# A change to a kernel

A Trainium2 kernel in raw Bass. Each change is traced through the code before it is run; then its result is given, and at the end why.

## The inputs

The reference program's inputs, by name, type and shape:

~~~text
x: float32 [1024, 512]
src: int32 [16384]
dst: int32 [16384]
L0_gnn_W: float32 [512, 512]
L0_gnn_b: float32 [512]
L0_ffn_router_w: float32 [512, 8]
L0_ffn_router_b: float32 [8]
L0_ffn_w1: float32 [8, 512, 1024]
L0_ffn_b1: float32 [8, 1024]
L0_ffn_wg: float32 [8, 1024, 1024]
L0_ffn_bg: float32 [8, 1024]
L0_ffn_wv: float32 [8, 1024, 1024]
L0_ffn_bv: float32 [8, 1024]
L0_ffn_w2: float32 [8, 1024, 512]
L0_ffn_b2: float32 [8, 512]
L1_gnn_wc: float32 [512, 512]
L1_gnn_wn: float32 [512, 512]
L1_gnn_bias: float32 [512]
L1_ffn_Wr: float32 [512, 8]
L1_ffn_br: float32 [8]
L1_ffn_W1: float32 [8, 512, 256]
L1_ffn_W2: float32 [8, 512, 256]
L1_ffn_W3: float32 [8, 256, 512]
~~~

## The kernel

This version passes the check below. Parts that the changes do not touch are left out, as marked.

~~~python
import concourse.bass as bass
from concourse import mybir
from contextlib import ExitStack
def gnn_moe_two_layer_kernel(
    nc, x, src, dst, gnn0_w, gnn0_b, router0_w, router0_b, w1, b1, wg, bg, wv, bv, w2, b2,
    wc, wn, gnn1_b, router1_w, router1_b, e1_w1, e1_w2, e1_w3, out,
):
    f32, bf16, f16, i32 = mybir.dt.float32, mybir.dt.bfloat16, mybir.dt.float16, mybir.dt.int32
    ALU = mybir.AluOpType
    ACT = mybir.ActivationFunctionType
    AX = mybir.AxisListType.X
    ds = bass.ds
# ... lines 13 to 22 left out
    H1 = e1_w1.shape[2]
    HK1 = H1 // P
# ... lines 25 to 33 left out
    UPP, DOWNP = W1P + WGP, WVP + W2P
    EP = UPP + DOWNP
    RING = 6
    ctx = ExitStack()
    with ctx:
# ... lines 39 to 52 left out
        U = sb("U", [P, (2 * UPP + DOWNP) * PIECE + SPARE])
# ... lines 54 to 84 left out
        def load_up(eng, q, g, e):
            blocks = sorted(up_group(q, g))
            w, first = (w1, blocks[0] - W1_AT[q]) if g == 0 else (wg, blocks[0] - WG_AT[q])
            part = w[ds(e, 1), first * P:(first + len(blocks)) * P, :].rearrange("a (k p) c -> p (a k) c", p=P)
# ... lines 89 to 98 left out
        w2_flat = U[:, place(DOWN + WVP):place(DOWN + DOWNP)]
# ... lines 100 to 127 left out
        before = sb("before", [P, E, E])
# ... lines 129 to 159 left out
        PS = ctx.enter_context(nc.psum_tensor("PS", [P, 8, HALF], f32))
# ... lines 161 to 169 left out
        ring_in = [sem(f"ring_in{i}") for i in range(RING)]
# ... lines 171 to 182 left out
        with nc.Block() as block:
# ... lines 184 to 258 left out
            def _(dve):
# ... lines 260 to 286 left out
                for t in range(NT):
                    first = dve.value_load(etab[0:1, t:t + 1], min_val=0, max_val=NG - 1)
                    n = dve.value_load(etab[0:1, NT + t:NT + t + 1], min_val=1, max_val=NG)
                    with dve.Fori(0, n) as j:
# ... lines 291 to 294 left out
                        for c in range(CG):
                            nc.vector.tensor_scalar(oh_dst[:, ds(buf, 1), c, :],
                                                    iota_h[:, t * P:(t + 1) * P].rearrange("p (a n) -> p a n", a=1),
                                                    edges_T[:, 1, c, ds(k, 1)], None, ALU.is_equal)
                            last = nc.vector.tensor_scalar(oh_src[:, ds(buf, 1), c, :],
                                                           iota_h[:, :].rearrange("p (a n) -> p a n", a=1),
                                                           edges_T[:, 0, c, ds(k, 1)], None, ALU.is_equal)
                        last.then_inc(oh_ready[t], 1)
            @block.tensor
            def _(pe):
# ... lines 305 to 318 left out
                for t in range(NT):
# ... lines 320 to 326 left out
                    with pe.Fori(0, n) as j:
                        pe.wait_ge(oh_ready[t], j + 1)
                        buf = pe.snap(j % NOH)
                        for c in range(CG):
                            for b in range(2):
                                last = nc.tensor.matmul(acc[b], oh_dst[:, ds(buf, 1), c, :],
                                                        oh_src[:, ds(buf, 1), c, b * HALF:(b + 1) * HALF], start=False,
# ... lines 334 to 558 left out
        def load_down(eng, e, i):
            w, rows, first = (wv, P, i) if i < WVP else (w2, 2 * P, i - WVP)
            part = w[ds(e, 1), first * rows:(first + 1) * rows, :].rearrange("a (k p) c -> p (a k) c", p=P)
            to = ring[i % RING].rearrange("p (k c) -> p k c", k=rows // P)
            eng.dma_start(to, part).then_inc(ring_in[i % RING], 16)
# ... lines 564 to 570 left out
        def high_of_down(act, e, pieces):
            for i in pieces:
                act.wait_ge(ring_in[i % RING], e * (DOWNP // RING * 16) + 16 * (i // RING + 1))
                split_high(ring[i % RING], DOWN + i)
        def low_of_down(dve, e, pieces):
            for i in pieces:
                dve.wait_ge(hi_done, e * EP + (UPP + i + 1))
                split_low(ring[i % RING], DOWN + i)
        def high_of_up(act, e, q, g):
            act.wait_ge(up_in[g], e * 16 + 32)
            for n, block in enumerate(up_group(1 - q, g)):
                act.wait_ge(lo_done, e * EP + (UPP + DOWNP + g * (UPP // 3) + n - 1))
                split_high(raw_piece(1 - q, block), block)
        def low_of_up(dve, e, q, g):
            for n, block in enumerate(up_group(1 - q, g)):
                dve.wait_ge(hi_done, e * EP + (UPP + DOWNP + g * (UPP // 3) + n + 1))
                dve.wait_ge(lo_done, e * EP + (UPP + DOWNP + g * (UPP // 3) + n))
                split_low(raw_piece(1 - q, block), block)
        with nc.Block() as block:
            r0 = route[0]
            @block.sync
            def _(sp):
# ... lines 593 to 598 left out
                for i in range(RING):
# ... lines 600 to 611 left out
                nc.vector.tensor_tensor(rt[:, 1], rt[:, 0], spread(sm[:, 0, :], P, NT, E), ALU.subtract).then_inc(r0.exp_in, 1)
                dve.wait_ge(r0.exp_out, 1)
                own(nc.vector.tensor_reduce(sm[:, 2, :], rt[:, 2], AX, ALU.add))
                own(nc.vector.reciprocal(sm[:, 3, :], sm[:, 2, :]))
                own(nc.vector.tensor_tensor(rt[:, 0], rt[:, 2], spread(sm[:, 3, :], P, NT, E), ALU.mult))
                top_two(own)
                nc.vector.tensor_copy(gate[:, :, :], topv[:, :, :])
                nc.vector.tensor_tensor(oh_b[:, :, :], rt[:, 1], rt[:, 2], ALU.add).then_inc(r0.mask_ready, 1)
                slot_tables(own, dve, r0, rtab, [rt[:, 1], rt[:, 2]])
                packed, field = sm[0:1, 0, 0:E], sm[0:1, 2, 0:E]
                own(nc.vector.scalar_tensor_tensor(packed, nexp[0:1, 1, :], 16.0, nexp[0:1, 0, :], ALU.mult, ALU.add))
                for latest in (1, 2, NT):
                    own(nc.vector.tensor_scalar(field, nexp[0:1, 0, :], -1.0, float(latest), ALU.add, ALU.min))
                    own(nc.vector.tensor_scalar(field[:, E - 1:E], nexp[0:1, 0, E - 1:E], 0.0, 15.0, ALU.mult, ALU.add))
                    own(nc.vector.scalar_tensor_tensor(packed, packed, 16.0, field, ALU.mult, ALU.add))
                own(nc.vector.tensor_copy(plan[0:1, :], packed))
                for i in range(UPP):
                    dve.wait_ge(hi_done, i + 1)
                    if i > 0:
                        dve.wait_ge(lo_done, i)
                    split_low(raw_piece(0, UP0 + i), UP0 + i)
            @block.scalar
            def _(act):
                norm_std(act, r0)
                xnt_copies(act, r0, XNT)
                act.wait_ge(r0.exp_in, 1)
                nc.scalar.activation(rt[:, 2], rt[:, 1], ACT.Exp).then_inc(r0.exp_out, 1)
                for g in range(3):
                    act.wait_ge(up_in[g], 32 if g < 2 else 16)
                    for i in up_group(0, g):
                        if i >= UP0 + 2:
                            act.wait_ge(lo_done, i - UP0 - 1)
                        split_high(raw_piece(0, i), i)
            @block.tensor
            def _(pe):
                pe.wait_ge(r_in, 64)
                transposes_and_logits(pe, r0, XNT, rw_sb)
                positions(pe, r0)
            @block.gpsimd
            def _(pool):
                scatter(pool, r0, slots0_x, 2)
        (h_ps, xtr_ps, xT_high, xT_ready, h_biased, hT_high, hT_ready, g_ps, v_ps, g_biased, silu_done, v_ready,
         gated_ready, gtr_ps, gT_high, gT_ready, y_ps, y_free, y_sb, y_stored, xg_in) = (
            sem(n) for n in "h_ps xtr_ps xT_high xT_ready h_biased hT_high hT_ready g_ps v_ps g_biased silu_done "
                            "v_ready gated_ready gtr_ps gT_high gT_ready y_ps y_free y_sb y_stored xg_in".split())
        all_stored, counts_in = sem("all_stored"), sem("counts_in")
        y_filled = sem("y_filled")
        def slots_of(eng, tab, e):
            n = eng.value_load(tab[0:1, ds(e, 1)], min_val=1, max_val=NT)
            base = eng.value_load(tab[0:1, ds(E + e, 1)], min_val=0, max_val=SLOTS0 - 3)
            return n, base
        def plan_of(eng, e):
            word = eng.value_load(plan[0:1, ds(e, 1)], min_val=0, max_val=SLOTS0 << 16)
            def field(shift, low, high):
                return nc.s_assert_within(eng.snap((word >> shift) & 15) if shift < 16 else eng.snap(word >> shift), low, high,
                                          skip_runtime_bounds_check_because="route0 packs it so")
            n, base, last = field(12, 1, NT), field(16, 0, SLOTS0 - 3), field(0, 0, 15)
            return n, base, (eng.snap(last & 8), field(8, 0, 15), field(4, 0, 15), last)
        def bank_blocks(bank):
            return PS[:, bank, :].rearrange("p (k t) -> p k t", k=HALF // P)
        with nc.Block() as block:
            @block.sync
            def _(sp):
                def down_pieces(e, pieces):
                    for i in pieces:
                        before_it = i - RING + 1 if i >= RING else i - RING + 1 + DOWNP - EP
                        sp.wait_ge(lo_done, e * EP + (UPP + before_it))
                        load_down(sp, e, i)
                sp.wait_ge(xg_in, 16)
                down_pieces(0, range(RING, DOWNP))
                load_up(sp, 1, 2, 1)
                total = sp.value_load(rtab[0:1, 2 * E:2 * E + 1], min_val=E, max_val=SLOTS0 - 2)
                with sp.Fori(0, total) as s:
                    sp.sem_inc(y_filled, 16)
                with sp.Fori(total, SLOTS0) as s:
                    sp.dma_start(slots0_y[ds(s * P, P), :], slots0_x[ds(s * P, P), :]).then_inc(y_filled, 16)
                sp.wait_ge(y_filled, SLOTS0 * 16)
                def load_expert(e, q, done):
                    down_pieces(e, range(RING))
                    sp.wait_ge(g_biased, done * 2)
                    sp.dma_start(bg_bc, bg[ds(e, 1), :].broadcast_to([P, H])).then_inc(bias_in, 16)
                    sp.wait_ge(v_ready, done * 2)
                    sp.dma_start(bv_bc, bv[ds(e, 1), :].broadcast_to([P, H])).then_inc(bias_in, 16)
                    down_pieces(e, range(RING, DOWNP))
                    if q is not None:
                        load_up(sp, 1 - q, 0, e + 1)
                    sp.wait_ge(y_sb, done)
                    sp.dma_start(b2_bc, b2[ds(e, 1), :].broadcast_to([P, D])).then_inc(b2_in, 16)
                    if q is not None:
                        for g in (1, 2):
                            load_up(sp, 1 - q, g, e + 1)
                with sp.Fori(0, (E - 2) // 2) as pair:
                    for q in (1, 0):
                        e = pair * 2 + (2 - q)
                        done = sp.value_load(rtab[0:1, ds(E + e, 1)], min_val=1, max_val=SLOTS0 - 2)
                        load_expert(e, q, done)
                done = sp.value_load(rtab[0:1, 2 * E - 1:2 * E], min_val=1, max_val=SLOTS0 - 2)
                load_expert(E - 1, None, done)
                sp.wait_ge(v_ps, done * 2)
                sp.dma_start(CAB, counts_d.rearrange("m t p s -> p (m t) s")).then_inc(counts_in, 16)
                sp.wait_ge(lo_done, UPP + EP * (E - 1) + DOWNP)
                sp.dma_start(X[:, :, :], x_saved.rearrange("(i p) d -> p i d", p=P)).then_inc(x_moved, 16)
            @block.gpsimd
            def _(pool):
                total = pool.value_load(rtab[0:1, 2 * E:2 * E + 1], min_val=E, max_val=SLOTS0 - 2)
                pool.dma_start(x_slot, slots0_x[0:P, :]).then_inc(xg_in, 16)
                with pool.Fori(1, total + 2) as s:
                    pool.wait_ge(xtr_ps, s)
                    pool.dma_start(x_slot, slots0_x[ds(s * P, P), :]).then_inc(xg_in, 16)
            @block.tensor
            def _(pe):
                def x_transposes():
                    for k in range(DK):
                        last = nc.tensor.transpose(PS[:, 7, k * P:(k + 1) * P], x_slot[:, k * P:(k + 1) * P], ident[:, :])
                    last.then_inc(xtr_ps, 1)
                def product(out, pairs, start, stop):
                    for n, (left, right) in enumerate(pairs):
                        for a, b in ((0, 0), (0, 1), (1, 0)):
                            last = nc.tensor.matmul(out, left(a), right(b), start=(start and n == 0 and a + b == 0),
                                                    stop=(stop and n == len(pairs) - 1 and a == 1))
                    return last
                def gate_or_value(first, n, bank, done, halfway=None):
                    pairs = [(lambda a, k=k: hT[:, a, k, :],
                              lambda b, k=k: half(first + k, b, range(n * HALF, (n + 1) * HALF))) for k in range(HK)]
                    product(PS[:, bank, :], pairs[:HK // 2], True, False)
                    if halfway is not None:
                        halfway()
                    product(PS[:, bank, :], pairs[HK // 2:], False, True).then_inc(done, 1)
                def gated_transposes(n):
                    for k in range(4):
                        at = n * HALF + k * P
                        last = nc.tensor.transpose(PS[:, 2 * n, k * P:(k + 1) * P], gated[:, at:at + P], ident[:, :])
                    last.then_inc(gtr_ps, 1)
                def hidden(q, s):
                    pe.wait_ge(xT_ready, s + 1)
                    for m in range(HK):
                        last = product(PS[:, m // 4, (m % 4) * P:(m % 4 + 1) * P], [
                            (lambda a, k=k: half(W1_AT[q] + k, a, range(m * P, (m + 1) * P)),
                             lambda b, k=k: xT[:, b, k, :]) for k in range(DK)], True, True)
                        if m % 4 == 3:
                            last.then_inc(h_ps, 1)
                pe.wait_ge(xg_in, 16)
                x_transposes()
                pe.wait_ge(lo_done, W1P)
                hidden(0, 0)
                pe.wait_ge(xg_in, 32)
                x_transposes()
                with pe.Fori(0, E // 2) as pair:
                    for q in range(2):
                        e = pair * 2 + q
                        n, base, (_, _, _, last_slot) = plan_of(pe, e)
                        with pe.Fori(0, n) as j:
                            s = base + j
                            pe.wait_ge(hT_ready, s * 2 + 2)
                            pe.wait_ge(lo_done, e * EP + UPP)
                            gate_or_value(WG_AT[q], 0, 2, g_ps)
                            gate_or_value(WG_AT[q], 1, 3, g_ps)
                            pe.wait_ge(lo_done, e * EP + UPP + WVP)
                            gate_or_value(DOWN, 0, 4, v_ps)
                            def first_transposes():
                                pe.wait_ge(gated_ready, s * 2 + 1)
                                gated_transposes(0)
                            gate_or_value(DOWN, 1, 5, v_ps, first_transposes)
                            pe.wait_ge(gT_ready, s * 2 + 1)
                            with pe.If(j < last_slot):
                                hidden(q, s + 1)
                            with pe.If(j == last_slot):
                                pe.wait_ge(lo_done, e * EP + EP + W1P)
                                hidden(1 - q, s + 1)
# ... lines 781 to 786 left out
                            for h in range(2):
                                if h == 1:
                                    pe.wait_ge(gT_ready, s * 2 + 2)
                                last = product(PS[:, 6, :], [
# ... lines 791 to 795 left out
            def _(dve):
# ... lines 797 to 800 left out
                def hidden_whole(e, s):
                    for h in range(2):
                        dve.wait_ge(h_ps, s * 2 + 1 + h)
                        bias = b1T[:, ds(e * HK + h * 4, 4)].rearrange("p (k a) -> p k a", a=1)
# ... lines 805 to 824 left out
                with dve.Fori(0, E // 2) as pair:
                    for q in range(2):
                        e = pair * 2 + q
                        n, base, times = plan_of(dve, e)
                        def split_ahead(g):
                            with dve.If(j == times[g]):
                                low_of_up(dve, e, q, g)
                        def gated_half(s, h):
                            cols = slice(h * HALF, (h + 1) * HALF)
                            dve.wait_ge(v_ps, s * 2 + 1 + h)
                            nc.vector.scalar_tensor_tensor(PS[:, 4 + h, :], PS[:, 4 + h, :], 1.0 / (W_UP * H_UP),
                                                           bv_bc[:, cols], ALU.mult, ALU.add).then_inc(v_ready, 1)
                            dve.wait_ge(v_ready, s * 2 + 1 + h)
                            dve.wait_ge(silu_done, s * 2 + 1 + h)
                            nc.vector.tensor_tensor(gated[:, cols], gated[:, cols], PS[:, 4 + h, :],
                                                    ALU.mult).then_inc(gated_ready, 1)
                        with dve.Fori(0, n) as j:
                            s = base + j
                            with dve.If(j < 1):
                                low_of_down(dve, e, range(WVP, DOWNP))
                            dve.wait_ge(bias_in, e * 32 + 32)
                            for h in range(2):
                                cols = slice(h * HALF, (h + 1) * HALF)
                                dve.wait_ge(g_ps, s * 2 + 1 + h)
                                nc.vector.scalar_tensor_tensor(gated[:, cols], PS[:, 2 + h, :], 1.0 / (W_UP * H_UP),
                                                               bg_bc[:, cols], ALU.mult, ALU.add).then_inc(g_biased, 1)
                            split_ahead(0)
                            gated_half(s, 0)
                            low_of_gated(s, 0)
                            split_ahead(1)
                            gated_half(s, 1)
                            split_ahead(2)
                            with dve.If(j == times[3]):
                                hidden_whole(nc.s_assert_within(
                                    e + 1, 1, E - 1, skip_runtime_bounds_check_because="not for the last expert"), s + 1)
                            with dve.If(j < times[3]):
                                hidden_whole(e, s + 1)
                            low_of_hidden(s + 1)
                            low_of_gated(s, 1)
                            low_of_x(s + 2)
                            with dve.If(j == times[3]):
                                low_of_down(dve, e + 1, range(WVP))
                            dve.wait_ge(y_ps, s + 1)
                            dve.wait_ge(y_stored, s * 16 + 16)
                            dve.wait_ge(b2_in, e * 16 + 16)
                            nc.vector.scalar_tensor_tensor(y_slot, PS[:, 6, :], 1.0 / (W_UP * G_UP), b2_bc, ALU.mult,
                                                           ALU.add).then_inc(y_sb, 1)
                            dve.wait_ge(y_sb, s + 1)
                            dve.sem_inc(y_free, 1)
            @block.scalar
            def _(act):
                def high_of_x():
                    nc.scalar.activation(xT[:, 0, :, :], PS[:, 7, :].rearrange("p (k t) -> p k t", k=DK),
                                         ACT.Copy, scale=SPLIT).then_inc(xT_high, 1)
                nc.scalar.activation(sm[:, 7, 0:1], eps_t[:, 0:1], ACT.Silu)
                act.sem_inc(y_stored, 16)
                act.wait_ge(xtr_ps, 1)
                high_of_x()
                def high_of_hidden(s):
                    for h in range(2):
                        act.wait_ge(h_biased, s * 2 + 1 + h)
                        k = slice(4 * h, 4 * h + 4)
                        nc.scalar.activation(hT[:, 0, k, :], bank_blocks(h), ACT.Copy).then_inc(hT_high, 1)
                def high_of_gated(s, h):
                    act.wait_ge(gtr_ps, s * 2 + 1 + h)
                    k = slice(4 * h, 4 * h + 4)
                    nc.scalar.activation(gT[:, 0, k, :], PS[:, 2 * h, :].rearrange("p (k t) -> p k t", k=4),
                                         ACT.Copy, scale=G_UP).then_inc(gT_high, 1)
                high_of_hidden(0)
                act.wait_ge(xtr_ps, 2)
                high_of_x()
                high_of_down(act, 0, range(WVP))
                with act.Fori(0, E // 2) as pair:
                    for q in range(2):
                        e = pair * 2 + q
                        n, base, times = plan_of(act, e)
                        def split_ahead(g):
                            with act.If(j == times[g]):
                                high_of_up(act, e, q, g)
                        with act.Fori(0, n) as j:
                            s = nc.s_assert_within(base + j, 0, SLOTS0 - 3,
                                                   skip_runtime_bounds_check_because="the slots in use are fewer")
                            with act.If(j < 1):
                                high_of_down(act, e, range(WVP, DOWNP))
                            split_ahead(0)
                            for h in range(2):
# ... lines 911 to 918 stand in the diff
                            act.wait_ge(xtr_ps, s + 3)
                            high_of_x()
                            with act.If(j == times[3]):
                                high_of_down(act, e + 1, range(WVP))
                            act.wait_ge(y_sb, s + 1)
                            act.dma_start(slots0_y[ds(s * P, P), :], y_slot).then_inc(y_stored, 16)
                total = act.value_load(rtab[0:1, 2 * E:2 * E + 1], min_val=E, max_val=SLOTS0 - 2)
                act.wait_ge(y_stored, total * 16 + 16)
                act.sem_inc(all_stored, 1)
        w1_flat = U[:, place(DOWN):place(DOWN) + 2 * NT * D]
        picked = w1_flat.rearrange("p (i k d) -> p i k d", i=NT, k=2)
        XNT1 = w1_flat[:, 0:NT * D].rearrange("p (i k t) -> p i k t", i=NT, k=DK)
        XNT2 = U[:, place(DOWN) + 2 * NT * D:place(DOWN) + 3 * NT * D].rearrange("p (i k t) -> p i k t", i=NT, k=DK)
        XA1 = half_flat[:, 2 * NT * T:2 * NT * T + NT * D].rearrange("p (i d) -> p i d", i=NT)
        XB1 = half_flat[:, 2 * NT * T + NT * D:2 * NT * T + 2 * NT * D].rearrange("p (i d) -> p i d", i=NT)
        W12 = U[:, 0:E * DK * 2 * H1].rearrange("p (e k h) -> p e k h", e=E, k=DK)
        W3 = U[:, E * DK * 2 * H1:E * (DK * 2 * H1 + HK1 * D)].rearrange("p (e k d) -> p e k d", e=E, k=HK1)
        wc_sb = region(4096, DK, D)
        wn_sb = region(6144, DK, D)
        bias1_bc = region(8192, D)
        picked_in = [sem(f"picked_in{i}") for i in range(NT)]
        gnn1_in, mix1_in = (sem(n) for n in "gnn1_in mix1_in".split())
        indeg_ps, ut_ps, ut_sb, out1_ps, out1_done = (
            sem(n) for n in "indeg_ps ut_ps ut_sb out1_ps out1_done".split())
        mid = Norm("mid")
        cb_ready, cb_ps, parts_ready, ut_part = (sem(n) for n in "cb_ready cb_ps parts_ready ut_part".split())
        parts_f = rt[:, 0, 0, :]
        any_left = rt[:, 1, 0, 0:1]
        abs_out = half_flat[:, 2 * NT * T:3 * NT * T]
        zeros_f = region(8960, HALF // 2)
        zeros_h = region(8960, HALF, dt=bf16)
        with nc.Block() as block:
            @block.sync
            def _(sp):
                sp.wait_ge(picked_in[NT - 1], 32)
                sp.dma_start(wc_sb, wc.rearrange("(k p) d -> p k d", p=P)).then_inc(gnn1_in, 16)
                sp.dma_start(wn_sb, wn.rearrange("(k p) d -> p k d", p=P)).then_inc(gnn1_in, 16)
                sp.dma_start(bias1_bc, row_bc(gnn1_b, D)).then_inc(gnn1_in, 16)
            @block.gpsimd
            def _(pool):
                nc.gpsimd.memset(zeros_f, 0.0).then_inc(consts_ready, 1)
                for i in range(NT):
                    for k in range(2):
                        nc.gpsimd.indirect_dma_start(picked[:, i, k, :], None, slots0_y,
                                                     bass.IndirectOffsetOnAxis(dest_i[:, k, i:i + 1], 0)
                                                     ).then_inc(picked_in[i], 16)
            @block.vector
            def _(dve):
                def own(ins):
                    after(dve, dve_own, ins)
                dve.wait_ge(x_moved, 32)
                for i in range(NT):
                    dve.wait_ge(picked_in[i], 32)
                    own(nc.vector.scalar_tensor_tensor(X[:, i, :], picked[:, i, 0, :], gate[:, 0, i:i + 1], X[:, i, :],
                                                       ALU.mult, ALU.add))
                    own(nc.vector.scalar_tensor_tensor(X[:, i, :], picked[:, i, 1, :], gate[:, 1, i:i + 1], X[:, i, :],
                                                       ALU.mult, ALU.add))
                    nc.vector.bn_stats(bst[:, i, :], X[:, i, :])
                norm_stats(own, mid.stats, mid.std, gathered=True)
                dve.wait_ge(cb_ps, 1)
                own(nc.vector.tensor_reduce(parts_f[0:1, 0:1], PS[0:1, 4, 0:P], AX, ALU.max))
                nc.vector.tensor_scalar(parts[0:1, :], parts_f[0:1, 0:1], 0.0, 1.0, ALU.is_gt, ALU.add).then_inc(parts_ready, 1)
                norm_apply(own, dve, mid)
                for i in range(NT):
                    dve.wait_ge(xa_ready, NT + i + 1)
                    nc.vector.scalar_tensor_tensor(XB1[:, i, :], XN[:, i, :], SPLIT, XA1[:, i, :], ALU.mult,
                                                   ALU.subtract).then_inc(xs_ready, 1)
                dve.wait_ge(indeg_ps, 1)
                own(nc.vector.tensor_reduce(wdeg[:, :], PS[:, 5, 0:2 * NT].rearrange("p (i m) -> p i m", m=2), AX, ALU.add))
                own(nc.vector.reciprocal(wdeg[:, :], wdeg[:, :]))
                dve.wait_ge(gnn1_in, 48)
                for i in range(NT):
                    alpha, gamma = PS[:, 6 + i % 2, :], PS[:, 2 + i % 2, :]
                    own(nc.vector.tensor_tensor(X[:, i, :], X[:, i, :], bias1_bc, ALU.add))
                    dve.wait_ge(out1_ps, i + 1)
                    own(nc.vector.scalar_tensor_tensor(X[:, i, :], gamma, wdeg[:, i:i + 1], X[:, i, :], ALU.mult, ALU.add))
                    nc.vector.tensor_tensor(X[:, i, :], alpha, X[:, i, :], ALU.add).then_inc(out1_done, 1)
                    dve.wait_ge(out1_done, i + 1)
                    nc.vector.bn_stats(bst[:, i, :], X[:, i, :])
            @block.tensor
            def _(pe):
# ... lines 1000 to 1012 left out
                for g in range(2 * DK):
# ... lines 1014 to 1018 left out
                    with pe.Fori(0, n_parts) as m:
                        for x_part in (XA1, XB1):
                            for c in range(NT):
                                last = nc.tensor.matmul(PS[:, 2 + g % 2, :], x_part[:, c, dk * P:(dk + 1) * P],
                                                        CAB[:, ds(m * NT + c, 1), rh * HALF:(rh + 1) * HALF], start=False,
# ... lines 1024 to 1058 left out
        with nc.Block() as block:
            r1 = route[1]
            @block.sync
            def _(sp):
                for e in range(E):
                    sp.dma_start(W12[:, e, :, 0:H1], e1_w1[e].rearrange("(k p) h -> p k h", p=P)).then_inc(mix1_in, 16)
                    sp.dma_start(W12[:, e, :, H1:2 * H1], e1_w2[e].rearrange("(k p) h -> p k h", p=P)).then_inc(mix1_in, 16)
# ... lines 1066 to 1117 left out
                for i in range(NT):
                    nc.tensor.matmul(PS[:, 5, 0:E], ones_b[:, :], oh_b[:, i, :], start=(i == 0), stop=(i == NT - 1))
                for m, hot in enumerate((oh_b, oh2_b)):
                    for i in range(NT):
                        last = nc.tensor.matmul(PS[:, 5, E:2 * E], ones_b[:, :], hot[:, i, :], start=(m == 0 and i == 0),
                                                stop=(m == 1 and i == NT - 1))
                last.then_inc(r1.pairs_ps, 1)
                positions(pe, r1)
            @block.gpsimd
            def _(pool):
                scatter(pool, r1, slots1_x, 1)
        x1_slot = region(4096, D)
        x1T = region(4608, DK, P)
        y1_slot = region(5120, D)
        left = region(5632, H1)
        act_in = region(5888, H1)
        act_out = region(6144, H1)
        aT = region(6400, HK1, P)
        (ab_ps, x1tr_ps, x1T_ready, left_ready, prod_ready, gelu_done, atr_ps, aT_ready, y1_ps, y1_sb,
         y1_stored, x1_in) = (
            sem(n) for n in "ab_ps x1tr_ps x1T_ready left_ready prod_ready gelu_done atr_ps aT_ready y1_ps y1_sb "
                            "y1_stored x1_in".split())
        with nc.Block() as block:
            @block.sync
            def _(sp):
                total = sp.value_load(rtab1[0:1, 2 * E:2 * E + 1], min_val=E, max_val=SLOTS1 - 2)
                sp.sem_inc(y1_stored, 16)
                with sp.Fori(0, total) as s:
                    sp.wait_ge(y1_sb, s + 2)
                    sp.dma_start(slots1_y[ds(s * P, P), :], y1_slot).then_inc(y1_stored, 16)
                    sp.sem_inc(y_filled, 16)
                with sp.Fori(total, SLOTS1) as s:
                    sp.dma_start(slots1_y[ds(s * P, P), :], slots1_x[ds(s * P, P), :]).then_inc(y_filled, 16)
                sp.wait_ge(y_filled, (SLOTS0 + SLOTS1) * 16)
                sp.wait_ge(y1_stored, total * 16 + 16)
                sp.sem_inc(all_stored, 1)
            @block.gpsimd
            def _(pool):
                total = pool.value_load(rtab1[0:1, 2 * E:2 * E + 1], min_val=E, max_val=SLOTS1 - 2)
                pool.dma_start(x1_slot, slots1_x[0:P, :]).then_inc(x1_in, 16)
                with pool.Fori(1, total + 2) as s:
                    pool.wait_ge(x1tr_ps, s)
                    pool.dma_start(x1_slot, slots1_x[ds(s * P, P), :]).then_inc(x1_in, 16)
            @block.tensor
            def _(pe):
                def x_transposes():
                    for k in range(DK):
                        last = nc.tensor.transpose(PS[:, 7, k * P:(k + 1) * P], x1_slot[:, k * P:(k + 1) * P], ident[:, :])
                    last.then_inc(x1tr_ps, 1)
                def up(e, s):
                    for k in range(DK):
                        last = nc.tensor.matmul(PS[:, ds(s % 2 + 4, 1), :], x1T[:, k, :], W12[:, ds(e, 1), k, :],
                                                start=(k == 0), stop=(k == DK - 1))
                    last.then_inc(ab_ps, 1)
                pe.wait_ge(mix1_in, 48 * E)
                pe.wait_ge(x1_in, 16)
                x_transposes()
                pe.wait_ge(x1T_ready, 1)
                up(0, 0)
                pe.wait_ge(x1_in, 32)
                x_transposes()
                total = pe.value_load(rtab1[0:1, 2 * E:2 * E + 1], min_val=E, max_val=SLOTS1 - 2)
                with pe.Fori(0, total) as s:
                    here = pe.value_load(expert_of[0:1, ds(s, 1)], min_val=0, max_val=E - 1)
                    ahead = pe.value_load(expert_of[0:1, ds(s + 1, 1)], min_val=0, max_val=E - 1)
                    pe.wait_ge(gelu_done, s + 1)
                    for k in range(HK1):
                        last = nc.tensor.transpose(PS[:, 1, k * P:(k + 1) * P], act_out[:, k * P:(k + 1) * P], ident[:, :])
                    last.then_inc(atr_ps, 1)
                    pe.wait_ge(x1T_ready, s + 2)
                    up(ahead, s + 1)
                    pe.wait_ge(x1_in, s * 16 + 48)
                    x_transposes()
                    pe.wait_ge(aT_ready, s + 1)
                    pe.wait_ge(y1_sb, s + 1)
                    for k in range(HK1):
                        last = nc.tensor.matmul(PS[:, 2, :], aT[:, k, :], W3[:, ds(here, 1), k, :],
                                                start=(k == 0), stop=(k == HK1 - 1))
                    last.then_inc(y1_ps, 1)
            @block.vector
# ... lines 1198 to 1226 stand in the diff
                    nc.scalar.activation(y1_slot, PS[:, 2, :], ACT.Copy).then_inc(y1_sb, 1)
        final_x, stored = sem("final_x"), sem("stored")
        with nc.Block() as block:
            @block.gpsimd
            def _(pool):
                for i in range(NT):
                    nc.gpsimd.indirect_dma_start(picked[:, i, 0, :], None, slots1_y,
                                                 bass.IndirectOffsetOnAxis(dest_i[:, 0, i:i + 1], 0)
                                                 ).then_inc(picked_in[i], 16)
            @block.vector
            def _(dve):
                def own(ins):
                    after(dve, dve_own, ins)
                for i in range(NT):
                    own(nc.vector.scalar_tensor_tensor(X[:, i, :], XN[:, i, :], coef[:, 1, i:i + 1], X[:, i, :],
                                                       ALU.mult, ALU.add))
                    dve.wait_ge(picked_in[i], 32 + 16)
                    nc.vector.scalar_tensor_tensor(X[:, i, :], picked[:, i, 0, :], coef[:, 0, i:i + 1], X[:, i, :],
                                                   ALU.mult, ALU.add).then_inc(final_x, 1)
            @block.sync
            def _(sp):
                for i in range(NT):
                    sp.wait_ge(final_x, i + 1)
                    sp.dma_start(out[i * P:(i + 1) * P, :], X[:, i, :]).then_inc(stored, 16)
                sp.wait_ge(stored, 16 * NT)
_INS = ['x', 'src', 'dst', 'L0_gnn_W', 'L0_gnn_b', 'L0_ffn_router_w', 'L0_ffn_router_b', 'L0_ffn_w1', 'L0_ffn_b1',
        'L0_ffn_wg', 'L0_ffn_bg', 'L0_ffn_wv', 'L0_ffn_bv', 'L0_ffn_w2', 'L0_ffn_b2', 'L1_gnn_wc', 'L1_gnn_wn',
        'L1_gnn_bias', 'L1_ffn_Wr', 'L1_ffn_br', 'L1_ffn_W1', 'L1_ffn_W2', 'L1_ffn_W3']
_OUTS = [((1024, 512), 'float32')]
def kernel(**inputs):
    import numpy as _np
    import concourse.bacc as _bacc
    from concourse import mybir as _mybir
    from concourse.bass_utils import run_bass_kernel_spmd as _run
    nc = _bacc.Bacc("TRN2", target_bir_lowering=False, num_devices=1)
    arrays, args = {}, []
    for name in _INS:
        a = _np.ascontiguousarray(inputs[name])
        arrays[f"in_{name}_dram"] = a
        args.append(nc.dram_tensor(f"in_{name}_dram", a.shape, _mybir.dt.from_np(a.dtype), kind="ExternalInput").ap())
    for i, (shape, dtype) in enumerate(_OUTS):
        dt = _mybir.dt.from_np(_np.dtype(dtype))
        args.append(nc.dram_tensor(f"out_{i}_dram", shape, dt, kind="ExternalOutput").ap())
    gnn_moe_two_layer_kernel(nc, *args)
    r = _run(nc, [arrays], core_ids=[0])
    got = tuple(r.results[0][f"out_{i}_dram"] for i in range(len(_OUTS)))
    return got[0]
~~~

## The check

Each version is built for the chip and then run in the instruction-level simulator with its race detector on. The run must end, and the outputs must be finite and agree with the reference within bounds. A version can fail by a data race, a semaphore race, a deadlock, NaN or inf, wrong values, a read of memory that it has not written, or a refusal by the build. The simulator fills memory that was never written with NaN and refuses most reads of bytes that still belong to an earlier tile. The race detector takes semaphore waits and drains, with what follows from them, as order. Queue order serves between TensorE's matmuls and transposes, except in the row-tile case below; on another engine it does not order a compute instruction's write after an earlier compute instruction's read, whatever the distance. It also counts as data races, when nothing orders them, two engines on one PSUM bank and 32-partition quadrant, reads included; two matmuls from different row tiles of one tiling mode into one bank and quadrant; and two Pool instructions in which different Q7 cores both read or both write the same 16 partitions, the cores being counted from each operand's start partition. A wait on an engine's compute instruction covers its earlier compute instructions. Most reads of SBUF or PSUM bytes last written under another tensor's name are refused, padding included.

## Change 1, to the kernel above

~~~diff
--- before.py
+++ after.py
@@ -911,8 +911,8 @@
                                 cols = slice(h * HALF, (h + 1) * HALF)
                                 act.wait_ge(g_biased, s * 2 + 1 + h)
                                 nc.scalar.activation(gated[:, cols], gated[:, cols], ACT.Silu).then_inc(silu_done, 1)
+                            split_ahead(1)
                             high_of_gated(s, 0)
-                            split_ahead(1)
                             split_ahead(2)
                             high_of_hidden(s + 1)
                             high_of_gated(s, 1)
@@ -1198,29 +1198,35 @@
             def _(dve):
                 def xT_copy():
                     nc.vector.tensor_copy(x1T, PS[:, 7, :].rearrange("p (k t) -> p k t", k=DK)).then_inc(x1T_ready, 1)
+                def product(s):
+                    bank = ds(s % 2 + 4, 1)
+                    nc.vector.tensor_copy(left, PS[:, bank, 0:H1]).then_inc(left_ready, 1)
+                    dve.wait_ge(left_ready, s + 1)
+                    nc.vector.tensor_tensor(act_in, PS[:, bank, H1:2 * H1], left, ALU.mult).then_inc(prod_ready, 1)
                 dve.wait_ge(x1tr_ps, 1)
                 xT_copy()
+                dve.wait_ge(ab_ps, 1)
+                product(0)
                 dve.wait_ge(x1tr_ps, 2)
-                dve.wait_ge(ab_ps, 1)
                 xT_copy()
                 total = dve.value_load(rtab1[0:1, 2 * E:2 * E + 1], min_val=E, max_val=SLOTS1 - 2)
                 with dve.Fori(0, total) as s:
-                    dve.wait_ge(ab_ps, s + 1)
-                    nc.vector.tensor_copy(left, PS[:, ds(s % 2 + 4, 1), 0:H1]).then_inc(left_ready, 1)
-                    dve.wait_ge(left_ready, s + 1)
-                    nc.vector.tensor_tensor(act_in, PS[:, ds(s % 2 + 4, 1), H1:2 * H1], left, ALU.mult).then_inc(prod_ready, 1)
                     dve.wait_ge(atr_ps, s + 1)
                     nc.vector.tensor_copy(aT, PS[:, 1, 0:H1].rearrange("p (k t) -> p k t", k=HK1)).then_inc(aT_ready, 1)
+                    dve.wait_ge(ab_ps, s + 2)
+                    product(s + 1)
                     dve.wait_ge(x1tr_ps, s + 3)
-                    dve.wait_ge(ab_ps, s + 2)
                     xT_copy()
             @block.scalar
             def _(act):
                 nc.scalar.activation(sm[:, 7, 0:1], eps_t[:, 0:1], ACT.Gelu)
                 act.sem_inc(y1_sb, 1)
                 total = act.value_load(rtab1[0:1, 2 * E:2 * E + 1], min_val=E, max_val=SLOTS1 - 2)
+                act.wait_ge(prod_ready, 1)
+                nc.scalar.activation(act_out, act_in, ACT.Gelu).then_inc(gelu_done, 1)
                 with act.Fori(0, total) as s:
-                    act.wait_ge(prod_ready, s + 1)
+                    act.wait_ge(atr_ps, s + 1)
+                    act.wait_ge(prod_ready, s + 2)
                     nc.scalar.activation(act_out, act_in, ACT.Gelu).then_inc(gelu_done, 1)
                     act.wait_ge(y1_ps, s + 1)
                     act.wait_ge(y1_stored, s * 16 + 16)
~~~

### Trace

1. Hunks in order.
 - Hunk 1, scalar block of layer 0: `split_ahead(1)` moves above `high_of_gated(s, 0)`. Touched: raw up pieces, `hi_done`, `lo_done`, `up_in[1]`, `gtr_ps`, `gT_high`, banks 0 and 2.
 - Hunk 2a, vector block of layer 1: the copy to `left` and the multiply into `act_in` become `product(s)`. One call comes before the loop, and `product(s + 1)` sits inside after the `aT` copy. Touched: banks 4, 5, 1 and 7, `left`, `act_in`, `ab_ps`, `left_ready`, `prod_ready`.
 - Hunk 2b, scalar block of layer 1: one Gelu comes before the loop, and the loop's Gelu waits for `atr_ps` s+1 and `prod_ready` s+2. Touched: `act_in`, `act_out`, `gelu_done`.

2. Sizes for hunk 1. `hidden` uses `half(W1_AT[q] + k, ...)` for k in range(DK). PS[:, 7] holds DK*128 = 512 columns, so DK = 4. `high_of_hidden` covers two runs of four, so HK = 8, and `gate_or_value` uses HK pieces for the gate. UPP = W1P + WGP is therefore 4 + 8 = 12 and UPP//3 = 4. The lines defining these are left out, but the piece indices agree. A group has four blocks, n = 0..3.

3. When does the moved call act? The plan packs min(nexp-1, 1) for `field(8, 0, 15)`, which is times[1]. For expert 0 with n = 1 slot the trip is j = 0; with more slots it is j = 1. Every expert except the last (field 15) meets it exactly once. The branch is therefore certain to be taken at e = 0.

4. ACT's new order on that trip, e = 0, q = 0, g = 1, with B = UPP + DOWNP:
 - `act.wait_ge(up_in[g], e * 16 + 32)`: needs 32. The earlier scalar block already waited for `up_in[1]` at 32, so this passes.
 - n = 0 needs `lo_done` >= B + 4 - 1 = B+3.
 - n = 1 needs B+4, that is, all of group 0. DVE gives these in its own `split_ahead(0)`. That call ran either this trip or an earlier one (times[0] = last & 8, which is 0 for an ordinary expert), before `gated_half(s, 0)`. Both pass.
 - n = 2 needs B+5, which is the first low piece of group 1.
 - n = 3 needs B+6.

5. Who gives B+5? Only DVE's `low_of_up(dve, e, q, 1)`, called from DVE's `split_ahead(1)`. DVE's trip reads `split_ahead(0)`, `gated_half(s, 0)`, `low_of_gated(s, 0)`, `split_ahead(1)`. Can DVE get past `low_of_gated(s, 0)` while ACT stands at n = 2?

6. `gated_half(s, 0)` first: it waits for `v_ps` and `silu_done` s*2+1. ACT issued both Silu activations before the moved call, so this part passes. PE then sees `gated_ready` s*2+1, transposes into bank 0 and raises `gtr_ps`.

7. `low_of_gated` lies in lines 805 to 824, left out. What the printed lines fix: `high_of_gated` writes gT[:, 0] and increments `gT_high`, while PE waits for `gT_ready` s*2+1. No printed line waits for `gT_high`. The low half is by its nature the scaled value minus the rounded high half, as layer 1's XB1 = XN*SPLIT - XA1 shows. Both halves come from bank 0, where the PSUM page says two engines together raise a collision, reads included. A DVE low step that did not wait for ACT's high step would therefore race even in the passing version. So `low_of_gated(s, 0)` has to wait for `gT_high` s*2+1.

8. That increment now comes from `high_of_gated(s, 0)`, which stands after `split_ahead(1)` in ACT's stream. The ring is:
 - ACT at n = 2 waits for `lo_done` B+5.
 - DVE, before its `split_ahead(1)`, waits for `gT_high` s*2+1.
 - ACT's high half is queued behind its own wait.

 An engine's stream is in order, so no schedule frees either. In the old order `high_of_gated(s, 0)` came first and DVE could reach its group 1.

9. Could other increments of `lo_done` meet B+5? Its other sources, `low_of_down`, the other groups' `low_of_up` and the earlier block's `split_low` loop, are all DVE splits. The next ones stand after the blocked point. SP and PE only wait on it in the printed lines. PE stops at `gT_ready`, SP later on `y_sb` or `lo_done`. The machine stops during the first expert.

10. Layer 1 start: does product(0) before the second xT_copy lose an order? PE runs `up(0, 0)` after `x1T_ready` 1, giving `ab_ps` 1. DVE waits for `ab_ps` 1, then `x1tr_ps` 2, then copies. The overwrite of `x1T` still follows up(0,0)'s reads.

11. Layer 1 buffers, trip s = 0. `product(1)` writes `left` and `act_in`, whose readers were product(0) and Gelu 1. DVE waited for `atr_ps` 1, which PE raises after `gelu_done` 1, which followed `prod_ready` 1. Both reads are ordered. Gelu 2 overwrites `act_out` after `atr_ps` 1, so PE's transposes have read it. A middle trip, s = 3, has the same chain at 4 and 5.

12. Banks: up(s+2) goes to bank s%2+4 on PE's trip s+1, after `gelu_done` s+2, hence after product(s+1) and product(s). Bank 1 is rewritten after PE's own `aT_ready` s+1 wait.

13. Layer 1 progress: product(s+1) needs `ab_ps` s+2. PE needs `x1T_ready` s+2 for that, and the preceding DVE trip gave it. Gelu s+2 then precedes the wait for `y1_ps` s+1, which needs only `aT_ready` and `y1_sb` s+1. No ring appears. The final extra product reads up(total), which PE computed before the change too, from the slot past the used ones. Its Gelu result is not stored.

14. Weighing: hunk 2 appears sound. Hunk 1 closes a ring between ACT and DVE through `lo_done` and `gT_high`, on every schedule and already at the first expert. One unseen link is the wait inside `low_of_gated`, which data dependence and the bank rule require. The forecast is a deadlock.

Verdict before the run: it deadlocks (chance of passing: 3 in 100).

### Result

The version deadlocked.

~~~text
DeadlockException: Deadlock detected!
simulate(): machine quiescent with 7 timeline(s) still parked — deadlock:
  Core 0: ACT waits for DVE, DVE waits for ACT.
  The program has branches, so an instruction said to be still to come may never run.
  Core 0: ACT is stuck at I-5389 (Activation, kernel.py:565): lo_done (Sem119) is 28 and must be >= 29. DVE I-4666 (TensorScalarPtr, kernel.py:567) adds 1 on each pass of its loop, and DVE is stuck in that loop at I-4738; 47 more instructions would add to it.
  Core 0: DVE is stuck at I-4738 (TensorScalarPtr, kernel.py:817): gT_high (Sem207) is 0 and must be >= 1. ACT I-5397 (Activation, kernel.py:891) would add 1, but comes 4 instructions after I-5389, where ACT is stuck; 3 more instructions would add to it.
  Core 0: SP is stuck at I-3400 (DMACopy, kernel.py:694): v_ready (Sem204) is 1 and must be >= 2. DVE I-4733 (TensorScalarPtr, kernel.py:835) adds 1 on each pass of its loop, and DVE is stuck in that loop at I-4738; 3 more instructions would add to it.
  Core 0: PE is stuck at I-3938 (RegisterAlu, just before kernel.py:730): gT_ready (Sem208) is 0 and must be >= 1. DVE I-4738 (TensorScalarPtr, kernel.py:817) would add 1, but DVE is stuck at it; 3 more instructions would add to it.
  Core 0: PL is stuck at I-8089 (FusedRegOps, just before kernel.py:720): xtr_ps (Sem194) is 2 and must be >= 3. PE I-4155 (Matmult, kernel.py:725) would add 1, but comes 204 instructions after I-3938, where PE is stuck; 1 more instruction would add to it.
~~~

## Trying a fix

Steps 5 to 8 found this fault. ACT's `lo_done` is 28, B+4 with B = 24, and needs 29, the first low piece of group 1; DVE needs `gT_high` 1. `split_ahead(1)`, moved in ACT alone, set it off. DVE must serve group 1 before `low_of_gated(s, 0)`, which keeps ACT's earlier split.

~~~diff
--- before.py
+++ after.py
@@ -851,6 +851,6 @@
                             split_ahead(0)
                             gated_half(s, 0)
+                            split_ahead(1)
                             low_of_gated(s, 0)
-                            split_ahead(1)
                             gated_half(s, 1)
                             split_ahead(2)
~~~

DVE reaches group 1 after `gated_half(s, 0)`, whose `v_ps` and `silu_done` counts come without the high half. ACT and DVE then finish the group together, and `gT_high` follows. The order of `hi_done` and `lo_done` increments stays the same. SP loads group 1 on earlier slots' counts. The risk is a left-out buffer placement that leaned on ACT's former `gtr_ps` wait; the current slot's `g_biased` already puts the previous expert's reads behind it. Chance of passing: 90 in 100.

The patched version passed the check.

The run confirms the patch against the check; it was not run on a chip. It cures the ring and keeps all of the change. It gives up DVE's freedom to make the low half of `gated` before group 1. Putting ACT's `high_of_gated(s, 0)` back before `split_ahead(1)` would also open the ring, but would take back hunk 1. No run tested the layer 1 hunks alone.

## Why change 1 failed

The rule comes from the code and the message: two in-order streams must not each wait for an increment that the other issues later. Before the change ACT issued `high_of_gated(s, 0)` ahead of `split_ahead(1)`, and DVE had the matching order, so each engine's wait was met by something the other could reach without passing a wait on a later step of the first.

A chip would hang too (not run), since the Trainium skill's page "Debugging Trainium Hangs" names unsatisfiable semaphore waits as a cause of hangs.

The trace in hindsight. The forecast was right. Step 8 decided it, with the exact value from steps 4 and 5. Step 7 rested on left-out lines when it inferred the wait inside `low_of_gated`; the message shows that wait. Step 2 also leaned on left-out definitions, and the message's count agrees with UPP = DOWNP = 12.

Step 9 is false in "SP later on `y_sb` or `lo_done`": SP is stuck with `v_ready` at 1 against 2, the line `sp.wait_ge(v_ready, done * 2)` with done = 1. Step 1 is false in listing bank 2 for hunk 1: `high_of_gated(s, 0)` reads only bank 0 (`PS[:, 2 * h, :]` with h = 0). Nothing in the forecast rested on it. Step 13 is too narrow in saying that `y1_ps` s+1 "needs only `aT_ready` and `y1_sb` s+1": PE's stream also waits for `x1_in` s*16+48 before that product. Pool raises it after `x1tr_ps` s+2, which PE has already given, so no ring follows.

The doubt in step 3, j = 0 or j = 1, is settled as j = 0: `gT_high` is still 0, so s = 0, and expert 0 has one slot. The layer 1 hunks of steps 10 to 13 stand in the patched version, which passed.

To carry over. When a block of handshakes is moved past another on one in-order engine, list the partner engine's order of the same blocks, and check that no wait in the moved block needs an increment that the partner issues only after something the moved block now delays. If the move is to stay, one cure is to move the partner's block to match.
